# A change to a kernel

A Trainium2 kernel in raw Bass. Each change is traced through the code before it is run; then its result is given, and at the end why.

## The inputs

From the reference program:

~~~python
kernel_name = 'mk_flamingo_gated_d1_seqx_r8_662c69'
~~~

The reference program's inputs, by name, type and shape:

~~~text
x: float32 [16, 128, 256]
ctx_2048: float32 [16, 128, 256]
g_xattn: float32 [1]
g_ffn: float32 [1]
L0_xattn_Wq: float32 [256, 256]
L0_xattn_bq: float32 [256]
L0_xattn_Wkv: float32 [256, 512]
L0_xattn_bkv: float32 [512]
L0_xattn_Wp: float32 [256, 256]
L0_xattn_bp: float32 [256]
L0_ffn_router_w: float32 [32, 256]
L0_ffn_expert_bias: float32 [32]
L0_ffn_gate_w: float32 [32, 128, 256]
L0_ffn_up_w: float32 [32, 128, 256]
L0_ffn_down_w: float32 [32, 256, 128]
L0_ffn_shared_gate_w: float32 [128, 256]
L0_ffn_shared_up_w: float32 [128, 256]
L0_ffn_shared_down_w: float32 [256, 128]
~~~

## The kernel

This version passes the check below.

~~~python
from contextlib import ExitStack
import numpy as np
import concourse.bass as bass
from concourse import mybir
ALU = mybir.AluOpType
ACT = mybir.ActivationFunctionType
AX = mybir.AxisListType
F32 = mybir.dt.float32
BF16 = mybir.dt.bfloat16
F16 = mybir.dt.float16
U8 = mybir.dt.uint8
U16 = mybir.dt.uint16
P = 128
ROUND = 1.5 * 2.0 ** 23
OFFSET = 1024.0
class Stage:
    def __init__(self, sem, step=1):
        self.sem, self.step, self.count = sem, step, 0
    def mark(self, instruction):
        instruction.then_inc(self.sem, self.step)
        self.count += self.step
        return self.sem, self.count
class Engine:
    def __init__(self, eng):
        self.eng, self.seen = eng, {}
    def need(self, *steps):
        for step in steps:
            if step is None:
                continue
            sem, value = step
            if self.seen.get(id(sem), 0) < value:
                self.seen[id(sem)] = value
                self.eng.wait_ge(sem, value)
        return self.eng
def build(nc, io):
    T, D = io["x"].shape
    H, HD = 16, D // 16
    E, S4 = io["router_wT"].shape[1], 4
    I = io["gateT"].shape[2]
    NT, C = T // P, D // P
    PAIRS = H // 2
    NE = E + 1
    LN255 = float(np.log(np.float64(255.0)))
    with ExitStack() as ctx:
        scopes = [ctx]
        def sb(name, shape, dt=F32):
            return scopes[-1].enter_context(nc.sbuf_tensor(name, shape, dt))
        def open_scope():
            scopes.append(ExitStack())
        def close_scope():
            scopes.pop().close()
        def stage(name, step=1):
            return Stage(ctx.enter_context(nc.semaphore(name)), step)
        pe, dve, act, pool, sp = (Engine(e) for e in (nc.tensor, nc.vector, nc.scalar, nc.gpsimd, nc.sync))
        x_sb = sb("x_sb", [P, NT, D])
        xn = sb("xn", [P, NT, D])
        xT = sb("xT", [P, C, T])
        cT = sb("cT", [P, C, T])
        wq = sb("wq", [P, C, D])
        wkv = sb("wkv", [P, C, 2 * D])
        wp = sb("wp", [P, C, D])
        rows = sb("rows", [1, 3 * D + 2])
        bv = sb("bv", [P, C])
        wr = sb("wr", [P, C, E])
        eb = sb("eb", [1, E])
        ones = sb("ones", [1, P])
        ident = sb("ident", [P, P])
        ident_b = sb("ident_b", [P, P], BF16)
        ident_h = sb("ident_h", [P, P], F16)
        gates = sb("gates", [P, 2])
        less_offset = sb("less_offset", [P, 1])
        S_ps = ctx.enter_context(nc.psum_tensor("S_ps", [P, 3, 2, 512], F32))
        T_ps = ctx.enter_context(nc.psum_tensor("T_ps", [P, 1, 512], F32))
        O_ps = ctx.enter_context(nc.psum_tensor("O_ps", [P, 2, D], F32))
        ld_x = stage("ld_x", 16)
        ld_w = stage("ld_w", 16)
        ld_c = stage("ld_c", 16)
        ld_l = stage("ld_l", 16)
        got_x = ld_x.mark(nc.sync.dma_start(x_sb[:], io["x"].rearrange("(n p) d -> p n d", p=P)))
        for src, dst in ((io["wq"], wq), (io["wkv"], wkv)):
            got_w = ld_w.mark(nc.sync.dma_start(dst[:], src.rearrange("(c p) d -> p c d", p=P)))
        got_w = ld_w.mark(nc.sync.dma_start(rows[:], io["rows"]))
        got_w = ld_w.mark(nc.sync.dma_start(bv[:], io["bv"]))
        got_c = ld_c.mark(nc.scalar.dma_start(cT[:], io["ctxT"].rearrange("(c p) t -> p c t", p=P)))
        got_l = ld_l.mark(nc.scalar.dma_start(wp[:], io["wp"].rearrange("(c p) d -> p c d", p=P)))
        got_l = ld_l.mark(nc.scalar.dma_start(wr[:], io["router_wT"].rearrange("(c p) e -> p c e", p=P)))
        got_l = ld_l.mark(nc.scalar.dma_start(eb[:], io["expert_bias"]))
        consts = stage("consts")
        made = consts.mark(nc.gpsimd.memset(ident[:], 0.0))
        pool.need(made)
        made = consts.mark(nc.gpsimd.affine_select(out=ident[:], in_=ident[:], compare_op=ALU.not_equal, fill=1.0,
                                                   base=0, pattern=[[-1, P]], channel_multiplier=1))
        pool.need(made)
        consts.mark(nc.gpsimd.tensor_copy(ident_b[:], ident[:]))
        consts.mark(nc.gpsimd.tensor_copy(ident_h[:], ident[:]))
        consts.mark(nc.gpsimd.memset(less_offset[:], -OFFSET))
        got_const = consts.mark(nc.gpsimd.memset(ones[:], 1.0))
        chain = stage("chain")
        def then(instruction):
            dve.need(chain.mark(instruction))
        root_s = stage("root_s")
        def inverse_root(out, var, tmp, y, n):
            then(nc.vector.tensor_scalar(tmp, var, 1e-5, None, ALU.add))
            act.need((chain.sem, chain.count))
            got = root_s.mark(nc.scalar.activation(y, tmp, ACT.Sqrt))
            dve.need(got)
            then(nc.vector.reciprocal(out, y))
            then(nc.vector.tensor_tensor(out, out, tmp, ALU.mult))
            then(nc.vector.tensor_tensor(out, out, y, ALU.add))
            then(nc.vector.tensor_scalar(out, out, 0.5, None, ALU.mult))
            then(nc.vector.reciprocal(out, out))
        stats = sb("stats", [P, NT, 6])
        mv = sb("mv", [P, NT, 2])
        rstd = sb("rstd", [P, NT])
        root_t = sb("root_t", [P, NT])
        root_y = sb("root_y", [P, NT])
        normed = stage("normed")
        def layer_norm():
            for n in range(NT):
                ins = nc.vector.bn_stats(stats[:, n, :], x_sb[:, n, :])
            then(ins)
            for n in range(NT):
                ins = nc.vector.bn_aggr(mv[:, n, :], stats[:, n, :])
            then(ins)
            inverse_root(rstd[:], mv[:, :, 1], root_t[:], root_y[:], NT)
            steps = []
            for n in range(NT):
                steps.append(normed.mark(nc.vector.tensor_scalar(xn[:, n, :], x_sb[:, n, :], mv[:, n, 0:1],
                                                                 rstd[:, n:n + 1], ALU.subtract, ALU.mult)))
            return steps
        turned = stage("turned")
        turned_out = stage("turned_out")
        free = {}
        def bank(k):
            return S_ps[:, k // 2, k % 2, :]
        def turn(src, dst, ready):
            out = []
            for g in range(NT // 2):
                k = g % 2
                pe.need(got_const, ready[2 * g], ready[2 * g + 1], free.get(k))
                for c in range(C):
                    for n in range(2):
                        ins = nc.tensor.transpose(bank(k)[:, (2 * c + n) * P:(2 * c + n + 1) * P],
                                                  src[:, 2 * g + n, c * P:(c + 1) * P], ident[:])
                got = turned.mark(ins)
                act.need(got)
                step = turned_out.mark(nc.scalar.copy(dst[:, :, 2 * g * P:(2 * g + 2) * P],
                                                      bank(k).rearrange("p (c t) -> p c t", c=C)))
                free[k] = step
                out.append(step)
            return out
        dve.need(got_x)
        steps = layer_norm()
        xT_steps = turn(xn, xT, steps)
        open_scope()
        qT = sb("qT", [P, PAIRS, T], BF16)
        kT = sb("kT", [P, PAIRS, T], BF16)
        v_int = sb("v_int", [P, NT, D], BF16)
        sq = sb("sq", [P, NT, H])
        neg_sq = sb("neg_sq", [P, NT, H])
        open_scope()
        vT = sb("vT", [P, C, T])
        proj = stage("proj")
        q4 = sb("q4", [P, 2, 2, H, 4, HD], BF16)
        quant = sb("quant", [P, 2, H, HD])
        kfull = sb("kfull", [P, 2, H, HD])
        rest1 = sb("rest1", [P, 2, H, HD])
        amax = sb("amax", [P, 2, H])
        rec = sb("rec", [P, 2, H])
        sk = sb("sk", [P, 2, H])
        then(nc.vector.memset(q4[:], 0.0))
        ready4 = stage("ready4")
        turn4 = stage("turn4")
        out4 = stage("out4")
        buf4_free = [None, None]
        def heads(row, w, w0, src, src_steps, scale, dst, keep_scale, split, count):
            for g in range(NT // 2):
                k = 2 + g % 2
                b = g % 2
                pe.need(src_steps[g], got_w, got_const, free.get(k))
                for n in range(2):
                    o = bank(k)[:, n * D:(n + 1) * D]
                    for c in range(C):
                        nc.tensor.matmul(o, src[:, c, (2 * g + n) * P:(2 * g + n + 1) * P], w[:, c, w0:w0 + D],
                                         start=(c == 0), stop=False)
                    ins = nc.tensor.matmul(o, ones[:], rows[:, row * D:(row + 1) * D], start=False, stop=True)
                dve.need(proj.mark(ins))
                ps = bank(k).rearrange("p (n h d) -> p n h d", n=2, h=H)
                then(nc.vector.tensor_reduce(amax[:], ps, AX.X, ALU.max, apply_absolute_value=True))
                s = keep_scale[:, 2 * g:2 * g + 2, :] if keep_scale is not None else sk[:]
                then(nc.vector.tensor_scalar(s, amax[:], scale / 127.0, 1e-8, ALU.mult, ALU.max))
                then(nc.vector.reciprocal(rec[:], s))
                if scale != 1.0:
                    then(nc.vector.tensor_scalar(rec[:], rec[:], scale, None, ALU.mult))
                rb = rec[:].unsqueeze(3).broadcast_to([P, 2, H, HD])
                ins = nc.vector.tensor_tensor(quant[:], ps, rb, ALU.mult)
                then(ins)
                free[k] = (chain.sem, chain.count)
                then(nc.vector.tensor_scalar(quant[:], quant[:], 127.0, -127.0, ALU.min, ALU.max))
                dve.need(buf4_free[b])
                if not split:
                    for n in range(2):
                        ins = nc.vector.tensor_scalar(q4[:, b, n, :, 0:3, :],
                                                      quant[:, n].unsqueeze(2).broadcast_to([P, H, 3, HD]),
                                                      ROUND, ROUND, ALU.add, ALU.subtract)
                else:
                    then(nc.vector.tensor_scalar(quant[:], quant[:], ROUND, ROUND, ALU.add, ALU.subtract))
                    sb_ = sk[:].unsqueeze(3).broadcast_to([P, 2, H, HD])
                    then(nc.vector.tensor_tensor(kfull[:], quant[:], sb_, ALU.mult))
                    hi, mid, lo = (q4[:, b, :, :, j, :] for j in range(3))
                    then(nc.vector.tensor_copy(hi, kfull[:]))
                    then(nc.vector.tensor_tensor(rest1[:], kfull[:], hi, ALU.subtract))
                    then(nc.vector.tensor_copy(mid, rest1[:]))
                    ins = nc.vector.tensor_tensor(lo, rest1[:], mid, ALU.subtract)
                step = ready4.mark(ins)
                for n in range(2):
                    k2 = 4 + n
                    pe.need(step, free.get(k2))
                    tb = bank(k2).bitcast(BF16)
                    for pair in range(PAIRS):
                        ins = nc.tensor.transpose(tb[:, pair * P:(pair + 1) * P],
                                                  q4[:, b, n, 2 * pair:2 * pair + 2, :, :].rearrange("p h s d -> p (h s d)"),
                                                  ident_b[:])
                    act.need(turn4.mark(ins))
                    t0 = (2 * g + n) * P
                    free[k2] = out4.mark(nc.scalar.copy(dst[:, :, t0:t0 + P],
                                                        tb.rearrange("p (c t) -> p c t", c=PAIRS)))
                buf4_free[b] = (turn4.sem, turn4.count)
            return (out4.sem, out4.count)
        k_ready = heads(1, wkv, 0, cT, [got_c] * 8, 1.0, kT, None, True, 0)
        q_ready = heads(0, wq, 0, xT, xT_steps, 0.25, qT, sq, False, 1)
        then(nc.vector.tensor_scalar(neg_sq[:], sq[:], -1.0, None, ALU.mult))
        vproj = stage("vproj")
        vout = stage("vout")
        for c in range(C):
            for t in range(T // 512):
                k = t % 2
                pe.need(free.get(k))
                for d in range(C):
                    ins = nc.tensor.matmul(bank(k), wkv[:, d, D + c * P:D + (c + 1) * P],
                                           cT[:, d, t * 512:(t + 1) * 512], start=(d == 0), stop=(d == C - 1))
                act.need(vproj.mark(ins))
                free[k] = vout.mark(nc.scalar.activation(vT[:, c, t * 512:(t + 1) * 512], bank(k), ACT.Identity,
                                                         bias=bv[:, c:c + 1]))
        dve.need((vout.sem, vout.count))
        vmax = sb("vmax", [P, C])
        sv = sb("sv", [P, C])
        rv = sb("rv", [P, C])
        vTi = sb("vTi", [P, C, T], BF16)
        then(nc.vector.tensor_reduce(vmax[:], vT[:], AX.X, ALU.max, apply_absolute_value=True))
        then(nc.vector.tensor_scalar(sv[:], vmax[:], 1.0 / 127.0, 1e-8, ALU.mult, ALU.max))
        then(nc.vector.reciprocal(rv[:], sv[:]))
        for c in range(C):
            ins = nc.vector.tensor_scalar(vT[:, c, :], vT[:, c, :], rv[:, c:c + 1], 127.0, ALU.mult, ALU.min)
        then(ins)
        then(nc.vector.tensor_scalar(vT[:], vT[:], -127.0, ROUND, ALU.max, ALU.add))
        ins = nc.vector.tensor_scalar(vTi[:], vT[:], ROUND, None, ALU.subtract)
        v_round = ready4.mark(ins)
        dve.need(got_l)
        for c in range(C):
            ins = nc.vector.tensor_scalar(wp[:, c, :], wp[:, c, :], sv[:, c:c + 1], None, ALU.mult)
        then(ins)
        wp_scaled = (chain.sem, chain.count)
        for g in range(NT // 4):
            k = 2 + g % 2
            pe.need(v_round, free.get(k))
            tb = bank(k).bitcast(BF16)
            for n in range(4):
                for c in range(C):
                    ins = nc.tensor.transpose(tb[:, (2 * n + c) * P:(2 * n + c + 1) * P],
                                              vTi[:, c, (4 * g + n) * P:(4 * g + n + 1) * P], ident_b[:])
            act.need(turn4.mark(ins))
            free[k] = out4.mark(nc.scalar.copy(v_int[:, 4 * g:4 * g + 4, :], tb.rearrange("p (n d) -> p n d", n=4)))
        v_ready = (out4.sem, out4.count)
        close_scope()
        NB_E = 2
        words = sb("words", [P, NB_E, T], U16)
        pT = sb("pT", [P, 2, 2, T // 2], BF16)
        hmax = sb("hmax", [P, 4, 2])
        nbias = sb("nbias", [P, 4, 1])
        nb_t = sb("nb_t", [P, 4, 1])
        psums = sb("psums", [P, NT, H, 2])
        norm = sb("norm", [P, NT, H])
        pool.need(q_ready, k_ready, v_ready, wp_scaled)
        filled = consts.mark(nc.gpsimd.memset(words[:], 0x6400))
        heads_out = xn
        s_mm, s_max, s_bias, s_exp = stage("s_mm"), stage("s_max"), stage("s_bias"), stage("s_exp")
        s_turn, s_evac, s_pv, s_norm = stage("s_turn"), stage("s_evac"), stage("s_pv"), stage("s_norm")
        U = NT * H
        score, expd, turnd, evac, pvd, biasd = {}, {}, {}, {}, {}, {}
        normd = {}
        bytes_of = words[:].bitcast(U8).rearrange("p b (t two) -> p b t two", two=2)
        word_f16 = words[:].bitcast(F16)
        t_bank = T_ps[:, 0, :].bitcast(F16)
        def do_scores(u, half):
            t, h = divmod(u, H)
            j = 2 * u + half
            pe.need(k_ready, q_ready, expd.get(j - 3), free.get(2 * (j % 3)), free.get(2 * (j % 3) + 1))
            r = 64 * (h % 2)
            for m in range(2):
                k0 = (2 * half + m) * 512
                ins = nc.tensor.matmul(S_ps[:, j % 3, m, :], qT[r:r + 64, h // 2, t * P:(t + 1) * P],
                                       kT[r:r + 64, h // 2, k0:k0 + 512], start=True, stop=True)
            score[j] = s_mm.mark(ins)
        def do_max(u, half):
            j = 2 * u + half
            dve.need(score[j], biasd.get(u - 4))
            s_max.mark(nc.vector.tensor_reduce(hmax[:, u % 4, half:half + 1], S_ps[:, j % 3, :, :], AX.XY, ALU.max))
        def do_bias(u):
            t, h = divmod(u, H)
            dve.need((s_max.sem, s_max.count), expd.get(2 * (u - 4) + 1))
            then(nc.vector.scalar_tensor_tensor(out=nb_t[:, u % 4, :], in0=hmax[:, u % 4, 0:1],
                                                scalar=hmax[:, u % 4, 1:2], in1=neg_sq[:, t, h:h + 1],
                                                op0=ALU.max, op1=ALU.mult))
            biasd[u] = s_bias.mark(nc.vector.tensor_scalar(nbias[:, u % 4, :], nb_t[:, u % 4, :], LN255, None, ALU.add))
        def do_exp(u, half):
            t, h = divmod(u, H)
            j = 2 * u + half
            act.need(biasd[u], filled, turnd.get((u - NB_E, half)))
            expd[j] = s_exp.mark(nc.scalar.activation(
                bytes_of[:, u % NB_E, half * (T // 2):(half + 1) * (T // 2), 0:1],
                S_ps[:, j % 3, :, :].rearrange("p m (n o) -> p (m n) o", o=1), ACT.Exp,
                bias=nbias[:, u % 4, :], scale=sq[:, t, h:h + 1], accum_out=psums[:, t, h, half:half + 1]))
        def do_turn(u, half):
            pe.need(expd[2 * u + half], evac.get((u, 0)) if half else evac.get((u - 1, 1)))
            for m in range(NT // 2):
                k0 = (half * (NT // 2) + m) * P
                ins = nc.tensor.transpose(t_bank[:, m * P:(m + 1) * P], word_f16[:, u % NB_E, k0:k0 + P], ident_h[:])
            turnd[u, half] = s_turn.mark(ins)
        def do_evac(u, half):
            e = act if half == 0 else dve
            e.need(turnd[u, half], pvd.get((u - 2, half)))
            o = pT[:, u % 2, half, :]
            if half == 0:
                ins = nc.scalar.activation(o, t_bank, ACT.Identity, bias=less_offset[:])
            else:
                ins = nc.vector.tensor_scalar(o, t_bank, OFFSET, None, ALU.subtract)
            evac[u, half] = (s_evac if half else s_evac0).mark(ins)
        s_evac0 = stage("s_evac0")
        def do_pv(u, half):
            t, h = divmod(u, H)
            pe.need(evac[u, half], v_ready, normd.get(t - 1))
            for m in range(NT // 2):
                kt = half * (NT // 2) + m
                ins = nc.tensor.matmul(O_ps[:, t % 2, h * HD:(h + 1) * HD], pT[:, u % 2, half, m * P:(m + 1) * P],
                                       v_int[:, kt, h * HD:(h + 1) * HD], start=(kt == 0), stop=(kt == NT - 1))
            pvd[u, half] = s_pv.mark(ins)
        def do_norm(t):
            dve.need(pvd[t * H + H - 1, 1], expd[2 * (t * H + H - 1) + 1])
            n = norm[:, t, :]
            then(nc.vector.tensor_tensor(n, psums[:, t, :, 0], psums[:, t, :, 1], ALU.add))
            then(nc.vector.reciprocal(n, n))
            then(nc.vector.tensor_scalar(n, n, 1e-8, None, ALU.max))
            normd[t] = s_norm.mark(nc.vector.tensor_tensor(
                heads_out[:, t, :].rearrange("p (h d) -> p h d", h=H), O_ps[:, t % 2, :].rearrange("p (h d) -> p h d", h=H),
                n.unsqueeze(2).broadcast_to([P, H, HD]), ALU.mult))
        for i in range(U + 2):
            a, b = i - 1, i - 2
            if i < U:
                do_scores(i, 0)
            if 0 <= a < U:
                do_exp(a, 0)
            if i < U:
                do_max(i, 0)
            if b >= 0:
                do_turn(b, 1)
                do_evac(b, 1)
                do_pv(b, 0)
            if i < U:
                do_scores(i, 1)
                do_max(i, 1)
                do_bias(i)
            if 0 <= a < U:
                do_turn(a, 0)
                do_exp(a, 1)
                do_evac(a, 0)
            if b >= 0:
                do_pv(b, 1)
                if b % H == H - 1:
                    do_norm(b // H)
        close_scope()
        open_scope()
        for k in range(6):
            free[k] = expd[2 * U - 1]
        hT = cT
        hT_steps = turn(heads_out, hT, [normd[t] for t in range(NT)])
        s_gate = stage("s_gate")
        pe.need(expd[2 * U - 1], evac[U - 1, 1])
        ins = nc.tensor.matmul(T_ps[:, 0, 0:2], ones[:], rows[:, 3 * D:3 * D + 2], start=True, stop=True)
        act.need(s_gate.mark(ins))
        gate_step = s_gate.mark(nc.scalar.activation(gates[:], T_ps[:, 0, 0:2], ACT.Tanh))
        dve.need(gate_step)
        pe.need(wp_scaled)
        s_res = stage("s_res")
        for g in range(NT // 2):
            k = 2 + g % 2
            pe.need(hT_steps[g], free.get(k))
            for n in range(2):
                o = bank(k)[:, n * D:(n + 1) * D]
                for c in range(C):
                    nc.tensor.matmul(o, hT[:, c, (2 * g + n) * P:(2 * g + n + 1) * P], wp[:, c, :],
                                     start=(c == 0), stop=False)
                ins = nc.tensor.matmul(o, ones[:], rows[:, 2 * D:3 * D], start=False, stop=True)
            dve.need(proj.mark(ins))
            xo = x_sb[:, 2 * g:2 * g + 2, :].rearrange("p n d -> p (n d)")
            free[k] = s_res.mark(nc.vector.scalar_tensor_tensor(out=xo, in0=bank(k), scalar=gates[:, 0:1], in1=xo,
                                                                op0=ALU.mult, op1=ALU.add))
        dve.need((s_res.sem, s_res.count), (turned.sem, turned.count))
        steps = layer_norm()
        x2_steps = turn(xn, xT, steps)
        lg = sb("lg", [P, NT, E])
        sc = sb("sc", [P, NT, E])
        t1 = sb("t1", [P, NT, E])
        t2 = sb("t2", [P, NT, E])
        SENT = -3.0e38
        choose = sb("choose", [P, NT, E + 8])
        chosen = sb("chosen", [P, NT, E + 8])
        top = sb("top", [P, NT, 8])
        prob = sb("prob", [P, NT, NE])
        psum1 = sb("psum1", [P, NT])
        bank_lg = bank(4)
        s_lg = stage("s_lg")
        pe.need(got_l, free.get(4))
        for n in range(NT):
            pe.need(x2_steps[n // 2])
            for c in range(C):
                ins = nc.tensor.matmul(bank_lg[:, n * E:(n + 1) * E], xT[:, c, n * P:(n + 1) * P], wr[:, c, :],
                                       start=(c == 0), stop=(c == C - 1))
        lg_done = s_lg.mark(ins)
        pe.need(free.get(5))
        ins = nc.tensor.matmul(bank(5)[:, 0:E], ones[:], eb[:], start=True, stop=True)
        eb_done = s_lg.mark(ins)
        dve.need(eb_done)
        ps_lg = bank_lg.rearrange("p (n e) -> p n e", n=NT)
        then(nc.vector.tensor_copy(lg[:], ps_lg))
        then(nc.vector.tensor_scalar(t1[:], lg[:], -1.0, None, ALU.mult))
        then(nc.vector.tensor_tensor(t1[:], lg[:], t1[:], ALU.min))
        act.need((chain.sem, chain.count))
        s_rt = stage("s_rt")
        act.need(s_rt.mark(nc.scalar.activation(t2[:], t1[:], ACT.Exp)))
        got = s_rt.mark(nc.scalar.activation(t1[:], t2[:], ACT.Ln, bias=1.0))
        dve.need(got)
        then(nc.vector.scalar_tensor_tensor(out=t1[:], in0=lg[:], scalar=0.0, in1=t1[:], op0=ALU.max, op1=ALU.add))
        act.need((chain.sem, chain.count))
        got = s_rt.mark(nc.scalar.activation(t2[:], t1[:], ACT.Sqrt))
        dve.need(got)
        then(nc.vector.tensor_scalar(t2[:], t2[:], 1e-18, None, ALU.max))
        then(nc.vector.reciprocal(sc[:], t2[:]))
        then(nc.vector.tensor_tensor(sc[:], sc[:], t1[:], ALU.mult))
        then(nc.vector.tensor_tensor(sc[:], sc[:], t2[:], ALU.add))
        then(nc.vector.tensor_scalar(sc[:], sc[:], 0.5, None, ALU.mult))
        then(nc.vector.memset(choose[:], SENT))
        then(nc.vector.tensor_tensor(choose[:, :, 0:E], sc[:], bank(5)[:, 0:E].unsqueeze(1).broadcast_to([P, NT, E]),
                                     ALU.add))
        for n in range(NT):
            ins = nc.vector.max(top[:, n, :], choose[:, n, :])
        then(ins)
        then(nc.vector.memset(top[:, :, S4:8], SENT))
        for n in range(NT):
            ins = nc.vector.match_replace(chosen[:, n, :], top[:, n, :], choose[:, n, :], 2.0 * -1.5e38)
        then(ins)
        then(nc.vector.tensor_tensor(prob[:, :, 0:E], chosen[:, :, 0:E], choose[:, :, 0:E], ALU.not_equal))
        then(nc.vector.tensor_tensor(prob[:, :, 0:E], prob[:, :, 0:E], sc[:], ALU.mult))
        then(nc.vector.tensor_reduce(psum1[:], prob[:, :, 0:E], AX.X, ALU.add))
        then(nc.vector.tensor_scalar(psum1[:], psum1[:], 1e-20, None, ALU.add))
        then(nc.vector.reciprocal(psum1[:], psum1[:]))
        then(nc.vector.tensor_scalar(psum1[:], psum1[:], 0.5, None, ALU.mult))
        then(nc.vector.tensor_tensor(prob[:, :, 0:E], prob[:, :, 0:E],
                                     psum1[:].unsqueeze(2).broadcast_to([P, NT, E]), ALU.mult))
        then(nc.vector.memset(prob[:, :, E:NE], 0.5))
        probs_step = (chain.sem, chain.count)
        probT = sb("probT", [NE, T])
        s_pt = stage("s_pt")
        for g in range(4):
            k = g % 2
            pe.need(probs_step, free.get(k))
            for n in range(4):
                ins = nc.tensor.transpose(bank(k)[0:NE, n * P:(n + 1) * P], prob[:, 4 * g + n, :], ident[:])
            act.need(turned.mark(ins))
            free[k] = s_pt.mark(nc.scalar.copy(probT[:, 512 * g:512 * (g + 1)], bank(k)[0:NE, :]))
        sp.need((s_pt.sem, s_pt.count))
        st_p = stage("st_p", 16)
        probs_stored = st_p.mark(nc.sync.dma_start(io["prob_scratch"], probT[:]))
        TB = 1024
        NSUB = TB // 512
        NTB = TB // P
        WB = 3
        HB = 2
        wg_sb = sb("wg_sb", [P, WB, C, I])
        wu_sb = sb("wu_sb", [P, WB, C, I])
        wd_sb = sb("wd_sb", [P, WB, D])
        pb_sb = sb("pb_sb", [P, WB, TB])
        gc = sb("gc", [P, 2, 512])
        uc = sb("uc", [P, 2, 512])
        th = sb("th", [P, 2, 512])
        gp = sb("gp", [P, 2, 512])
        hid = sb("hid", [P, HB, TB])
        ld_e = [stage(f"ld_e{n}", 16) for n in range(WB)]
        s_gu, s_gc, s_uc, s_th, s_gp, s_st, s_hid, s_dn = (
            stage(n) for n in ("s_gu", "s_gc", "s_uc", "s_th", "s_gp", "s_st", "s_hid", "s_dn"))
        def out_tile(n):
            if n < 4:
                return bank(4 + n // 2)[:, (n % 2) * D:(n % 2 + 1) * D]
            if n < 6:
                return T_ps[:, 0, (n % 2) * D:(n % 2 + 1) * D]
            return O_ps[:, n % 2, :]
        result = [sb(f"result{n}", [P, D]) for n in range(NTB)]
        st_o = stage("st_o", 16)
        s_fin = stage("s_fin")
        sp.need(probs_stored)
        act.need(probs_stored)
        gu_ready, gc_d, uc_d, gp_d, hid_d, dn_d, th_d, st_d = {}, {}, {}, {}, {}, {}, {}, {}
        fin = []
        items = [(b, e) for b in range(T // TB) for e in range(NE)]
        def load(i):
            b, e = items[i]
            w = i % WB
            sp.need(dn_d.get(i - WB), gp_d.get((i - WB, NSUB - 1)))
            ld_e[w].mark(nc.sync.dma_start(wg_sb[:, w], io["gateT"][e].rearrange("(c p) i -> p c i", p=P)))
            ld_e[w].mark(nc.sync.dma_start(wu_sb[:, w], io["upT"][e].rearrange("(c p) i -> p c i", p=P)))
            ld_e[w].mark(nc.sync.dma_start(wd_sb[:, w], io["downT"][e]))
            return ld_e[w].mark(nc.sync.dma_start(pb_sb[:, w], io["prob_scratch"][e:e + 1, b * TB:(b + 1) * TB]
                                                  .broadcast_to([P, TB])))
        loaded = {i: load(i) for i in range(WB)}
        def gate_up(i, s):
            b, e = items[i]
            j = NSUB * i + s
            t0 = b * TB + s * 512
            pe.need(loaded[i], gc_d.get(j - 2), uc_d.get(j - 2), free.get(j % 2), free.get(2 + j % 2))
            for w, o in ((wg_sb, bank(j % 2)), (wu_sb, bank(2 + j % 2))):
                for c in range(C):
                    ins = nc.tensor.matmul(o, w[:, i % WB, c, :], xT[:, c, t0:t0 + 512], start=(c == 0), stop=(c == C - 1))
            gu_ready[j] = s_gu.mark(ins)
        def hidden(i, s):
            j = NSUB * i + s
            q = j % 2
            dve.need(gu_ready[j], gp_d.get((i - 1, s)) if NSUB == 2 else None, th_d.get(j - 2))
            gc_d[j] = s_gc.mark(nc.vector.tensor_scalar(gc[:, q, :], bank(q), 7.0, -7.0, ALU.min, ALU.max))
            uc_d[j] = s_uc.mark(nc.vector.tensor_scalar(uc[:, q, :], bank(2 + q), 7.0, -7.0, ALU.min, ALU.max))
            act.need(gc_d[j], st_d.get(j - 2))
            th_d[j] = s_th.mark(nc.scalar.activation(th[:, q, :], gc[:, q, :], ACT.Tanh, scale=0.5))
            pool.need(loaded[i], gc_d[j], st_d.get(j - 2))
            gp_d[i, s] = s_gp.mark(nc.gpsimd.tensor_tensor(gp[:, q, :], gc[:, q, :], pb_sb[:, i % WB, s * 512:(s + 1) * 512],
                                                           ALU.mult))
            dve.need(th_d[j], gp_d[i, s])
            st_d[j] = s_st.mark(nc.vector.scalar_tensor_tensor(out=gp[:, q, :], in0=th[:, q, :], scalar=1.0,
                                                               in1=gp[:, q, :], op0=ALU.add, op1=ALU.mult))
            dve.need(st_d[j], uc_d[j], dn_d.get(i - HB))
            hid_d[i, s] = s_hid.mark(nc.vector.tensor_tensor(hid[:, i % HB, s * 512:(s + 1) * 512], gp[:, q, :],
                                                             uc[:, q, :], ALU.mult))
        def down(i):
            b, e = items[i]
            if e == 0 and b > 0:
                pe.need(fin[-1])
            if i == 0:
                pe.need(*(free.get(k) for k in (4, 5)), gate_step, eb_done, probs_step, lg_done)
            for n in range(NTB):
                pe.need(hid_d[i, n * P // 512])
                ins = nc.tensor.matmul(out_tile(n), hid[:, i % HB, n * P:(n + 1) * P], wd_sb[:, i % WB, :],
                                       start=(e == 0 and n % 2 == 0), stop=(e == NE - 1), skip_group_check=True)
            dn_d[i] = s_dn.mark(ins)
        def finish(b):
            for n in range(NTB):
                r = result[n]
                t = b * NTB + n
                dve.need(dn_d[b * NE + NE - 1], (st_o.sem, 16 * NTB * b) if b else None)
                fin.append(s_fin.mark(nc.vector.scalar_tensor_tensor(out=r[:], in0=out_tile(n), scalar=gates[:, 1:2],
                                                                     in1=x_sb[:, t, :], op0=ALU.mult, op1=ALU.add)))
                act.need(fin[-1])
                st_o.mark(nc.scalar.dma_start(io["out"].rearrange("(n p) d -> n p d", p=P)[t], r[:]))
        for i in range(len(items) + 1):
            if i < len(items):
                for s in range(NSUB):
                    gate_up(i, s)
            if i > 0:
                down(i - 1)
                if i - 1 + WB < len(items):
                    loaded[i - 1 + WB] = load(i - 1 + WB)
            if i > 0 and items[i - 1][1] == NE - 1:
                finish(items[i - 1][0])
            if i < len(items):
                for s in range(NSUB):
                    hidden(i, s)
        sp.need((st_o.sem, st_o.count), probs_stored)
        act.need((st_o.sem, st_o.count))
        close_scope()
def kernel(x, ctx_2048, g_xattn, g_ffn, L0_xattn_Wq, L0_xattn_bq, L0_xattn_Wkv, L0_xattn_bkv, L0_xattn_Wp,
           L0_xattn_bp, L0_ffn_router_w, L0_ffn_expert_bias, L0_ffn_gate_w, L0_ffn_up_w, L0_ffn_down_w,
           L0_ffn_shared_gate_w, L0_ffn_shared_up_w, L0_ffn_shared_down_w):
    import concourse.bacc as bacc
    from concourse.bass_utils import run_bass_kernel_spmd as run
    n = np.asarray
    D = x.shape[-1]
    bkv = n(L0_xattn_bkv)
    arrays = {
        "x": n(x).reshape(-1, D),
        "ctxT": n(ctx_2048).reshape(-1, D).T,
        "wq": n(L0_xattn_Wq), "wkv": n(L0_xattn_Wkv), "wp": n(L0_xattn_Wp),
        "rows": np.concatenate([n(L0_xattn_bq), bkv[:D], n(L0_xattn_bp), n(g_xattn).reshape(1),
                                n(g_ffn).reshape(1)])[None, :],
        "bv": bkv[D:].reshape(-1, 128).T,
        "router_wT": n(L0_ffn_router_w).T,
        "expert_bias": n(L0_ffn_expert_bias)[None, :],
        "gateT": np.concatenate([n(L0_ffn_gate_w), n(L0_ffn_shared_gate_w)[None]]).transpose(0, 2, 1),
        "upT": np.concatenate([n(L0_ffn_up_w), n(L0_ffn_shared_up_w)[None]]).transpose(0, 2, 1),
        "downT": np.concatenate([n(L0_ffn_down_w), n(L0_ffn_shared_down_w)[None]]).transpose(0, 2, 1),
    }
    arrays = {k: np.ascontiguousarray(a) for k, a in arrays.items()}
    nc = bacc.Bacc("TRN2", target_bir_lowering=False, num_devices=1)
    io = {k: nc.dram_tensor(f"in_{k}", a.shape, mybir.dt.from_np(a.dtype), kind="ExternalInput").ap()
          for k, a in arrays.items()}
    T = arrays["x"].shape[0]
    io["out"] = nc.dram_tensor("out_y", (T, D), F32, kind="ExternalOutput").ap()
    io["prob_scratch"] = nc.dram_tensor("prob_scratch", (arrays["gateT"].shape[0], T), F32, kind="Internal").ap()
    build(nc, io)
    r = run(nc, [{f"in_{k}": a for k, a in arrays.items()}], core_ids=[0])
    return r.results[0]["out_y"].reshape(x.shape)
~~~

## The check

Each version is built for the chip and then run in the instruction-level simulator with its race detector on. The run must end, and the outputs must be finite and agree with the reference within bounds. A version can fail by a data race, a semaphore race, a deadlock, NaN or inf, wrong values, a read of memory that it has not written, or a refusal by the build. The simulator fills memory that was never written with NaN and refuses most reads of bytes that still belong to an earlier tile. The race detector takes semaphore waits and drains, with what follows from them, as order. Queue order serves between TensorE's matmuls and transposes, except in the row-tile case below; on another engine it does not order a compute instruction's write after an earlier compute instruction's read, whatever the distance. It also counts as data races, when nothing orders them, two engines on one PSUM bank and 32-partition quadrant, reads included; two matmuls from different row tiles of one tiling mode into one bank and quadrant; and two Pool instructions in which different Q7 cores both read or both write the same 16 partitions, the cores being counted from each operand's start partition. A wait on an engine's compute instruction covers its earlier compute instructions. Most reads of SBUF or PSUM bytes last written under another tensor's name are refused, padding included.

## Change 1, to the kernel above

~~~diff
--- before.py
+++ after.py
@@ -54,8 +54,6 @@
         pe, dve, act, pool, sp = (Engine(e) for e in (nc.tensor, nc.vector, nc.scalar, nc.gpsimd, nc.sync))
         x_sb = sb("x_sb", [P, NT, D])
         xn = sb("xn", [P, NT, D])
-        xT = sb("xT", [P, C, T])
-        cT = sb("cT", [P, C, T])
         wq = sb("wq", [P, C, D])
         wkv = sb("wkv", [P, C, 2 * D])
         wp = sb("wp", [P, C, D])
@@ -68,10 +66,19 @@
         ident_b = sb("ident_b", [P, P], BF16)
         ident_h = sb("ident_h", [P, P], F16)
         gates = sb("gates", [P, 2])
-        less_offset = sb("less_offset", [P, 1])
-        S_ps = ctx.enter_context(nc.psum_tensor("S_ps", [P, 3, 2, 512], F32))
-        T_ps = ctx.enter_context(nc.psum_tensor("T_ps", [P, 1, 512], F32))
-        O_ps = ctx.enter_context(nc.psum_tensor("O_ps", [P, 2, D], F32))
+        banks = ctx.enter_context(nc.psum_tensor("banks", [P, 8, 512], F32))
+        open_scope()
+        qT = sb("qT", [P, H, T], BF16)
+        kT = sb("kT", [P, PAIRS, T], BF16)
+        v_int = sb("v_int", [P, NT, D], BF16)
+        v_corr = sb("v_corr", [P, NT // 2, D], F16)
+        minus_offset = sb("minus_offset", [P, P], F16)
+        sq = sb("sq", [P, NT, H])
+        neg_sq = sb("neg_sq", [P, NT, H])
+        open_scope()
+        xT = sb("xT", [P, C, T])
+        cT = sb("cT", [P, C, T])
+        vT = xn[:].rearrange("p n d -> p (n d)").rearrange("p (c t) -> p c t", c=C)
         ld_x = stage("ld_x", 16)
         ld_w = stage("ld_w", 16)
         ld_c = stage("ld_c", 16)
@@ -93,8 +100,10 @@
         pool.need(made)
         consts.mark(nc.gpsimd.tensor_copy(ident_b[:], ident[:]))
         consts.mark(nc.gpsimd.tensor_copy(ident_h[:], ident[:]))
-        consts.mark(nc.gpsimd.memset(less_offset[:], -OFFSET))
         got_const = consts.mark(nc.gpsimd.memset(ones[:], 1.0))
+        zeroed = consts.mark(nc.gpsimd.memset(qT[:], 0.0))
+        consts.mark(nc.gpsimd.memset(v_corr[:], 0.0))
+        consts_all = consts.mark(nc.gpsimd.memset(minus_offset[:], -OFFSET))
         chain = stage("chain")
         def then(instruction):
             dve.need(chain.mark(instruction))
@@ -132,7 +141,7 @@
         turned_out = stage("turned_out")
         free = {}
         def bank(k):
-            return S_ps[:, k // 2, k % 2, :]
+            return banks[:, k, :]
         def turn(src, dst, ready):
             out = []
             for g in range(NT // 2):
@@ -152,14 +161,6 @@
         dve.need(got_x)
         steps = layer_norm()
         xT_steps = turn(xn, xT, steps)
-        open_scope()
-        qT = sb("qT", [P, PAIRS, T], BF16)
-        kT = sb("kT", [P, PAIRS, T], BF16)
-        v_int = sb("v_int", [P, NT, D], BF16)
-        sq = sb("sq", [P, NT, H])
-        neg_sq = sb("neg_sq", [P, NT, H])
-        open_scope()
-        vT = sb("vT", [P, C, T])
         proj = stage("proj")
         q4 = sb("q4", [P, 2, 2, H, 4, HD], BF16)
         quant = sb("quant", [P, 2, H, HD])
@@ -223,8 +224,13 @@
                                                   ident_b[:])
                     act.need(turn4.mark(ins))
                     t0 = (2 * g + n) * P
-                    free[k2] = out4.mark(nc.scalar.copy(dst[:, :, t0:t0 + P],
-                                                        tb.rearrange("p (c t) -> p c t", c=PAIRS)))
+                    tb = tb.rearrange("p (c t) -> p c t", c=PAIRS)
+                    if split:
+                        free[k2] = out4.mark(nc.scalar.copy(dst[:, :, t0:t0 + P], tb))
+                    else:
+                        act.need(zeroed)
+                        nc.scalar.copy(dst[0:64, 0:H:2, t0:t0 + P], tb[0:64])
+                        free[k2] = out4.mark(nc.scalar.copy(dst[64:P, 1:H:2, t0:t0 + P], tb[64:P]))
                 buf4_free[b] = (turn4.sem, turn4.count)
             return (out4.sem, out4.count)
         k_ready = heads(1, wkv, 0, cT, [got_c] * 8, 1.0, kT, None, True, 0)
@@ -239,22 +245,22 @@
                 for d in range(C):
                     ins = nc.tensor.matmul(bank(k), wkv[:, d, D + c * P:D + (c + 1) * P],
                                            cT[:, d, t * 512:(t + 1) * 512], start=(d == 0), stop=(d == C - 1))
-                act.need(vproj.mark(ins))
+                act.need(vproj.mark(ins), (turned.sem, turned.count))
                 free[k] = vout.mark(nc.scalar.activation(vT[:, c, t * 512:(t + 1) * 512], bank(k), ACT.Identity,
                                                          bias=bv[:, c:c + 1]))
         dve.need((vout.sem, vout.count))
         vmax = sb("vmax", [P, C])
         sv = sb("sv", [P, C])
         rv = sb("rv", [P, C])
-        vTi = sb("vTi", [P, C, T], BF16)
-        then(nc.vector.tensor_reduce(vmax[:], vT[:], AX.X, ALU.max, apply_absolute_value=True))
+        vTi = xT[:].bitcast(BF16)[:, :, 0:T]
+        then(nc.vector.tensor_reduce(vmax[:], vT, AX.X, ALU.max, apply_absolute_value=True))
         then(nc.vector.tensor_scalar(sv[:], vmax[:], 1.0 / 127.0, 1e-8, ALU.mult, ALU.max))
         then(nc.vector.reciprocal(rv[:], sv[:]))
         for c in range(C):
             ins = nc.vector.tensor_scalar(vT[:, c, :], vT[:, c, :], rv[:, c:c + 1], 127.0, ALU.mult, ALU.min)
         then(ins)
-        then(nc.vector.tensor_scalar(vT[:], vT[:], -127.0, ROUND, ALU.max, ALU.add))
-        ins = nc.vector.tensor_scalar(vTi[:], vT[:], ROUND, None, ALU.subtract)
+        then(nc.vector.tensor_scalar(vT, vT, -127.0, ROUND, ALU.max, ALU.add))
+        ins = nc.vector.tensor_scalar(vTi, vT, ROUND, None, ALU.subtract)
         v_round = ready4.mark(ins)
         dve.need(got_l)
         for c in range(C):
@@ -272,123 +278,137 @@
             act.need(turn4.mark(ins))
             free[k] = out4.mark(nc.scalar.copy(v_int[:, 4 * g:4 * g + 4, :], tb.rearrange("p (n d) -> p n d", n=4)))
         v_ready = (out4.sem, out4.count)
+        ones_b = sb("ones_b", [P, 2], BF16)
+        vs_hi = sb("vs_hi", [2, 512], F16)
+        vs_lo = sb("vs_lo", [2, 512])
+        then(nc.vector.memset(ones_b[:], 1.0))
+        dve.need(got_const, consts_all)
+        pe.need((chain.sem, chain.count), v_ready)
+        for g in range(NT // 4):
+            k = 2 + g % 2
+            pe.need(free.get(k))
+            for n in range(4):
+                ins = nc.tensor.matmul(bank(k)[0:2, (n // 2) * D:(n // 2 + 1) * D], ones_b[:], v_int[:, 4 * g + n, :],
+                                       start=(n % 2 == 0), stop=(n % 2 == 1))
+            dve.need(turn4.mark(ins))
+            sums = bank(k)[0:2, :]
+            then(nc.vector.tensor_copy(vs_hi[:], sums))
+            then(nc.vector.tensor_tensor(vs_lo[:], sums, vs_hi[:], ALU.subtract))
+            free[k] = (chain.sem, chain.count)
+            then(nc.vector.tensor_scalar(vs_lo[:], vs_lo[:], ident[0:2, 1:2], None, ALU.mult))
+            then(nc.vector.scalar_tensor_tensor(out=v_corr[0:2, 2 * g:2 * g + 2, :].rearrange("p n d -> p (n d)"),
+                                                in0=vs_hi[:], scalar=ident[0:2, 0:1], in1=vs_lo[:],
+                                                op0=ALU.mult, op1=ALU.add))
+        v_ready2 = (chain.sem, chain.count)
         close_scope()
-        NB_E = 2
-        words = sb("words", [P, NB_E, T], U16)
-        pT = sb("pT", [P, 2, 2, T // 2], BF16)
-        hmax = sb("hmax", [P, 4, 2])
-        nbias = sb("nbias", [P, 4, 1])
-        nb_t = sb("nb_t", [P, 4, 1])
+        NB = 3
+        words = sb("words", [P, NB, T], U16)
+        pT = sb("pT", [P, NB, NT, P], F16)
+        MR = 8
+        hmax = sb("hmax", [P, MR, 4])
+        htwo = sb("htwo", [P, MR, 2])
+        nb_t = sb("nb_t", [P, MR, 1])
+        nbias = sb("nbias", [P, MR, 1])
         psums = sb("psums", [P, NT, H, 2])
         norm = sb("norm", [P, NT, H])
-        pool.need(q_ready, k_ready, v_ready, wp_scaled)
+        pool.need(q_ready, k_ready, v_ready, wp_scaled, v_ready2)
         filled = consts.mark(nc.gpsimd.memset(words[:], 0x6400))
         heads_out = xn
-        s_mm, s_max, s_bias, s_exp = stage("s_mm"), stage("s_max"), stage("s_bias"), stage("s_exp")
-        s_turn, s_evac, s_pv, s_norm = stage("s_turn"), stage("s_evac"), stage("s_pv"), stage("s_norm")
+        s_mm, s_max, s_two, s_neg, s_bias, s_exp = (stage(n) for n in ("s_mm", "s_max", "s_two", "s_neg", "s_bias", "s_exp"))
+        s_sc, s_pv, s_norm = stage("s_sc"), stage("s_pv"), stage("s_norm")
+        s_turn = [stage(f"s_turn{n}", 16) for n in range(NB)]
         U = NT * H
-        score, expd, turnd, evac, pvd, biasd = {}, {}, {}, {}, {}, {}
-        normd = {}
+        scored, maxd, scored2, expd, turnd, pvd, biasd, normd = ({} for _ in range(8))
         bytes_of = words[:].bitcast(U8).rearrange("p b (t two) -> p b t two", two=2)
         word_f16 = words[:].bitcast(F16)
-        t_bank = T_ps[:, 0, :].bitcast(F16)
-        def do_scores(u, half):
+        def score(out, u, k0):
             t, h = divmod(u, H)
-            j = 2 * u + half
-            pe.need(k_ready, q_ready, expd.get(j - 3), free.get(2 * (j % 3)), free.get(2 * (j % 3) + 1))
-            r = 64 * (h % 2)
-            for m in range(2):
-                k0 = (2 * half + m) * 512
-                ins = nc.tensor.matmul(S_ps[:, j % 3, m, :], qT[r:r + 64, h // 2, t * P:(t + 1) * P],
-                                       kT[r:r + 64, h // 2, k0:k0 + 512], start=True, stop=True)
-            score[j] = s_mm.mark(ins)
-        def do_max(u, half):
-            j = 2 * u + half
-            dve.need(score[j], biasd.get(u - 4))
-            s_max.mark(nc.vector.tensor_reduce(hmax[:, u % 4, half:half + 1], S_ps[:, j % 3, :, :], AX.XY, ALU.max))
+            return nc.tensor.matmul(out, qT[:, h, t * P:(t + 1) * P], kT[:, h // 2, k0:k0 + 512], start=True, stop=True)
+        def do_scores_max(u, m):
+            j = 4 * u + m
+            pe.need(k_ready, q_ready, maxd.get(j - 3), free.get(j % 3))
+            scored[j] = s_mm.mark(score(bank(j % 3), u, m * 512))
+        def do_max(u, m):
+            j = 4 * u + m
+            dve.need(scored[j], biasd.get(u - MR))
+            maxd[j] = s_max.mark(nc.vector.tensor_reduce(hmax[:, u % MR, m:m + 1], bank(j % 3), AX.X, ALU.max))
         def do_bias(u):
             t, h = divmod(u, H)
-            dve.need((s_max.sem, s_max.count), expd.get(2 * (u - 4) + 1))
-            then(nc.vector.scalar_tensor_tensor(out=nb_t[:, u % 4, :], in0=hmax[:, u % 4, 0:1],
-                                                scalar=hmax[:, u % 4, 1:2], in1=neg_sq[:, t, h:h + 1],
-                                                op0=ALU.max, op1=ALU.mult))
-            biasd[u] = s_bias.mark(nc.vector.tensor_scalar(nbias[:, u % 4, :], nb_t[:, u % 4, :], LN255, None, ALU.add))
+            r = u % MR
+            pool.need(maxd[4 * u + 3], expd.get(2 * (u - MR) + 1), q_ready)
+            pool.need(s_two.mark(nc.gpsimd.tensor_scalar(htwo[:, r, :], hmax[:, r, 0:2], hmax[:, r, 2:3],
+                                                         hmax[:, r, 3:4], ALU.max, ALU.max)))
+            pool.need(s_neg.mark(nc.gpsimd.tensor_scalar(nb_t[:, r, :], htwo[:, r, 0:1], htwo[:, r, 1:2],
+                                                         neg_sq[:, t, h:h + 1], ALU.max, ALU.mult)))
+            biasd[u] = s_bias.mark(nc.gpsimd.tensor_scalar(nbias[:, r, :], nb_t[:, r, :], LN255, None, ALU.add))
+        def do_scores_exp(u, half):
+            j = 2 * u + half
+            pe.need(expd.get(j - 2), free.get(3 + 2 * (j % 2)), free.get(4 + 2 * (j % 2)))
+            for m in range(2):
+                ins = score(bank(3 + 2 * (j % 2) + m), u, (2 * half + m) * 512)
+            scored2[j] = s_sc.mark(ins)
         def do_exp(u, half):
             t, h = divmod(u, H)
             j = 2 * u + half
-            act.need(biasd[u], filled, turnd.get((u - NB_E, half)))
+            b0 = 3 + 2 * (j % 2)
+            act.need(scored2[j], biasd[u], filled, turnd.get(u - NB))
             expd[j] = s_exp.mark(nc.scalar.activation(
-                bytes_of[:, u % NB_E, half * (T // 2):(half + 1) * (T // 2), 0:1],
-                S_ps[:, j % 3, :, :].rearrange("p m (n o) -> p (m n) o", o=1), ACT.Exp,
-                bias=nbias[:, u % 4, :], scale=sq[:, t, h:h + 1], accum_out=psums[:, t, h, half:half + 1]))
-        def do_turn(u, half):
-            pe.need(expd[2 * u + half], evac.get((u, 0)) if half else evac.get((u - 1, 1)))
-            for m in range(NT // 2):
-                k0 = (half * (NT // 2) + m) * P
-                ins = nc.tensor.transpose(t_bank[:, m * P:(m + 1) * P], word_f16[:, u % NB_E, k0:k0 + P], ident_h[:])
-            turnd[u, half] = s_turn.mark(ins)
-        def do_evac(u, half):
-            e = act if half == 0 else dve
-            e.need(turnd[u, half], pvd.get((u - 2, half)))
-            o = pT[:, u % 2, half, :]
-            if half == 0:
-                ins = nc.scalar.activation(o, t_bank, ACT.Identity, bias=less_offset[:])
-            else:
-                ins = nc.vector.tensor_scalar(o, t_bank, OFFSET, None, ALU.subtract)
-            evac[u, half] = (s_evac if half else s_evac0).mark(ins)
-        s_evac0 = stage("s_evac0")
-        def do_pv(u, half):
+                bytes_of[:, u % NB, half * (T // 2):(half + 1) * (T // 2), 0:1],
+                banks[:, b0:b0 + 2, :].rearrange("p m (n o) -> p (m n) o", o=1), ACT.Exp,
+                bias=nbias[:, u % MR, :], scale=sq[:, t, h:h + 1], accum_out=psums[:, t, h, half:half + 1]))
+        def do_turn(u):
+            sp.need(expd[2 * u + 1], pvd.get(u - NB))
+            turnd[u] = s_turn[u % NB].mark(nc.sync.dma_start_transpose(pT[:, u % NB, :, :], word_f16[:, u % NB, :]))
+        def do_pv(u):
             t, h = divmod(u, H)
-            pe.need(evac[u, half], v_ready, normd.get(t - 1))
-            for m in range(NT // 2):
-                kt = half * (NT // 2) + m
-                ins = nc.tensor.matmul(O_ps[:, t % 2, h * HD:(h + 1) * HD], pT[:, u % 2, half, m * P:(m + 1) * P],
-                                       v_int[:, kt, h * HD:(h + 1) * HD], start=(kt == 0), stop=(kt == NT - 1))
-            pvd[u, half] = s_pv.mark(ins)
+            cols = slice(h * HD, (h + 1) * HD)
+            pe.need(turnd[u], v_ready, v_ready2, normd.get(t - 1))
+            for kt in range(NT):
+                ins = nc.tensor.matmul(bank(7)[:, cols], pT[:, u % NB, kt, :], v_int[:, kt, cols],
+                                       start=(kt == 0), stop=(kt == NT - 1))
+                if kt % 2 == 0:
+                    nc.tensor.matmul(bank(7)[:, cols], minus_offset[:], v_corr[:, kt // 2, cols], start=False, stop=False)
+            pvd[u] = s_pv.mark(ins)
         def do_norm(t):
-            dve.need(pvd[t * H + H - 1, 1], expd[2 * (t * H + H - 1) + 1])
+            dve.need(pvd[t * H + H - 1], expd[2 * (t * H + H - 1) + 1])
             n = norm[:, t, :]
             then(nc.vector.tensor_tensor(n, psums[:, t, :, 0], psums[:, t, :, 1], ALU.add))
             then(nc.vector.reciprocal(n, n))
             then(nc.vector.tensor_scalar(n, n, 1e-8, None, ALU.max))
             normd[t] = s_norm.mark(nc.vector.tensor_tensor(
-                heads_out[:, t, :].rearrange("p (h d) -> p h d", h=H), O_ps[:, t % 2, :].rearrange("p (h d) -> p h d", h=H),
+                heads_out[:, t, :].rearrange("p (h d) -> p h d", h=H), bank(7)[:, 0:D].rearrange("p (h d) -> p h d", h=H),
                 n.unsqueeze(2).broadcast_to([P, H, HD]), ALU.mult))
-        for i in range(U + 2):
-            a, b = i - 1, i - 2
+        LAG_X, LAG_V = 2, 5
+        for i in range(U + LAG_V):
+            a, v = i - LAG_X, i - LAG_V
+            for half in range(2):
+                if i < U:
+                    for m in range(2 * half, 2 * half + 2):
+                        do_scores_max(i, m)
+                        do_max(i, m)
+                if 0 <= a < U:
+                    do_scores_exp(a, half)
+                    do_exp(a, half)
             if i < U:
-                do_scores(i, 0)
-            if 0 <= a < U:
-                do_exp(a, 0)
-            if i < U:
-                do_max(i, 0)
-            if b >= 0:
-                do_turn(b, 1)
-                do_evac(b, 1)
-                do_pv(b, 0)
-            if i < U:
-                do_scores(i, 1)
-                do_max(i, 1)
                 do_bias(i)
             if 0 <= a < U:
-                do_turn(a, 0)
-                do_exp(a, 1)
-                do_evac(a, 0)
-            if b >= 0:
-                do_pv(b, 1)
-                if b % H == H - 1:
-                    do_norm(b // H)
+                do_turn(a)
+            if v >= 0:
+                do_pv(v)
+                if v % H == H - 1:
+                    do_norm(v // H)
         close_scope()
         open_scope()
-        for k in range(6):
+        for k in range(7):
             free[k] = expd[2 * U - 1]
-        hT = cT
+        hT = sb("hT", [P, C, T])
+        xT = sb("x2T", [P, C, T])
         hT_steps = turn(heads_out, hT, [normd[t] for t in range(NT)])
         s_gate = stage("s_gate")
-        pe.need(expd[2 * U - 1], evac[U - 1, 1])
-        ins = nc.tensor.matmul(T_ps[:, 0, 0:2], ones[:], rows[:, 3 * D:3 * D + 2], start=True, stop=True)
+        pe.need(expd[2 * U - 1])
+        ins = nc.tensor.matmul(bank(6)[:, 0:2], ones[:], rows[:, 3 * D:3 * D + 2], start=True, stop=True)
         act.need(s_gate.mark(ins))
-        gate_step = s_gate.mark(nc.scalar.activation(gates[:], T_ps[:, 0, 0:2], ACT.Tanh))
+        gate_step = s_gate.mark(nc.scalar.activation(gates[:], bank(6)[:, 0:2], ACT.Tanh))
         dve.need(gate_step)
         pe.need(wp_scaled)
         s_res = stage("s_res")
@@ -499,11 +519,7 @@
         s_gu, s_gc, s_uc, s_th, s_gp, s_st, s_hid, s_dn = (
             stage(n) for n in ("s_gu", "s_gc", "s_uc", "s_th", "s_gp", "s_st", "s_hid", "s_dn"))
         def out_tile(n):
-            if n < 4:
-                return bank(4 + n // 2)[:, (n % 2) * D:(n % 2 + 1) * D]
-            if n < 6:
-                return T_ps[:, 0, (n % 2) * D:(n % 2 + 1) * D]
-            return O_ps[:, n % 2, :]
+            return bank(4 + n // 2)[:, (n % 2) * D:(n % 2 + 1) * D]
         result = [sb(f"result{n}", [P, D]) for n in range(NTB)]
         st_o = stage("st_o", 16)
         s_fin = stage("s_fin")
~~~

### Trace

1. The hunks, in order.
 - Allocation: `xT`, `cT` go to an inner scope. `S_ps`, `T_ps`, `O_ps` become `banks` [P,8,512]. `qT` grows to H planes; `v_corr`, `minus_offset` are new; `vT` is a view of `xn`.
 - Constants: Pool memsets of `qT`, `v_corr`, `minus_offset`; `less_offset` goes.
 - `bank`, and the old scope lines.
 - `heads`: the q evacuation splits in two.
 - V part: a wait on `turned`; `vTi` is a view of `xT`.
 - New sums into `v_corr`.
 - Attention: banks 0-2 for max, 3-6 for exp, 7 for PV; DMA transpose; bias on Pool.
 - Tail: new `hT`, `x2T`, gate in bank 6, `out_tile` in banks 4-7.

2. Space. T=2048, D=256, C=2, NT=16. Outer: 32768+2048+4096+2048+3080+8+12E+512+512+256+256+8 = 45592+12E. Middle: 65536+32768+8192+4096+256+1024+1024 = 112896. Inner: 32768+384+128+192+8192+6144+384+24+4+1024+2048 = 51292. The sum is 209780+12E. The logits share one bank, so 16E ≤ 512 and E ≤ 32, giving at most 210164 against about 212,800. About 2.6 KB is left for padding, so it fits, narrowly.

3. `stats`, `mv`, `rstd`, `root_t`, `root_y` are now taken in the inner scope, yet `layer_norm()` runs again after it closes. Are their bytes shared then? They lie 145664 bytes past the middle scope's start. The attention tensors take 12288+12288+128+64+32+32+2048+1024 = 27904 bytes where `xT`/`cT` (32768) stood, short of `stats`. The last scope holds `hT`, `x2T` (32768), router tiles, `probT` 8192, weights with I=128 (9216), `pb_sb` 12288, four 4096 tiles, `hid` 8192, results 8192: about 95 KB plus router tiles. It also stays below. Each use rewrites `stats` before reading it, under its own name. No overlap follows.

4. `vT` over `xn`. The PE reads `xn` in `turn`; ACT overwrites it. `act.need(vproj.mark(ins), (turned.sem, turned.count))` waits for all 8 turns. The DVE writes of `xn` precede through `normed`. The final `heads_out` writes by DVE follow its own chained reads. Ordered.

5. `vTi` over `xT`. The q projection reads `xT`; DVE waits `proj` for every group before it reaches the `vTi` write. The view takes 2048 of 4096 bf16 per plane, is written whole, and is read by the PE after `v_round` under the name `xT`.

6. q split. Even heads hold rows 0-63, odd heads 64-127, from the pair's (h s d) order. `dst[0:64, 0:H:2]` and `dst[64:P, 1:H:2]` have 8 planes each, matching `tb`. The other halves are zeros from Pool, awaited by `act.need(zeroed)`. The unmarked first copy is covered by the mark of the second. The 128-row contraction equals the old 64-row one, since half of `qT` is zero.

7. `v_corr`. Each half bank sums two tiles of `v_int`; M=2. The second group's start clears bits only after the first group has ended. `vs_hi` is the fp16 rounding, `vs_lo` the rest; `ident[0:2,0:1]` is (1,0) and `ident[0:2,1:2]` is (0,1), so row 0 gets hi and row 1 gets lo, both representable. DVE waits `consts_all` before overwriting the memset; `free[k]` is set after both PSUM reads. PE waits `v_ready2`, which also implies `minus_offset`.

8. Does the correction match? Words are 1024+byte in fp16. Plane kt//2 covers tiles kt and kt+1; it is added at even kt, eight times, with weight −1024. Total −1024·sum(v). All belong to the group opened at kt=0 and closed at 15. The PV product mixes F16 `pT` with BF16 `v_int`; the Trainium skill does not say that two 2-byte types may not be mixed, so a residual risk stays.

9. Max path. j=0,1,2 use banks 0,1,2; j=3 needs `maxd[0]`. DVE writes `hmax` slot u%8 after `biasd[u-8]`. Pool waits `maxd[4u+3]`: `htwo` = (max(h0,h2,h3), max(h1,h2,h3)), then their max times `neg_sq`, then LN255. Each Pool read of a Pool result has a wait. Reuse of `nb_t` and `nbias` waits `expd[2(u-8)+1]`, behind `biasd[u-8]`. `neg_sq` is covered by Pool's `v_ready2` wait.

10. Exp path. j even uses banks 3,4, odd 5,6; PE waits `expd[j-2]`, plus the old `free`. `act.need(scored2[j], biasd[u], filled, turnd.get(u - NB))` protects word slot u%3 from the DMA read.

11. Transposes. Dtype is 2-byte, destination SBUF, issued from SP, 128 partitions: this meets the Trainium skill's page on DMA. [128,2048] into [128,16,128] gives key-in-tile on partitions, as PV indexes it. All come from one stream, so its corruption rule for two streams is not met. Could `s_turn` be met by two DMAs? One semaphore per slot; DMA u waits `pvd[u-3]`, whose PE waited the full 16 of u-3. First trips reach 16 on each, u=3 takes slot 0 to 32. No mixing. The 32-byte alignment of `words` and `pT` rests on the allocator, not printed.

12. Bank 7 is single now. PV of head 0 in t=1 waits `normd[0]`, so DVE's read is done; `do_norm(t)` waits `pvd` of head 15.

13. Deadlock. At i, `do_turn(i-2)` waits `pvd[i-5]`, issued in that iteration on PE. PE before it needs `expd` up to i-2, and those need `turnd[i-5]`, which needs `pvd[i-8]`. The chain goes back in time. The last trips U+2..U+4 only run PV for the remaining three units; `do_norm(15)` closes.

14. Tail. `free[0..6] = expd[2U-1]` implies `biasd[U-1]`, hence all `maxd`. `hT` overwrites `qT` bytes by ACT after a PE turn, hence after all PE score reads. The rebound `xT` is x2T, filled by the second `turn` before the router and `gate_up`. Down waits `gate_step`, `lg_done`, `eb_done`; bank 7 is clear through the `normd` waits.

15. No step gives a fault. The riskiest new access is the DMA read and rewrite of `words`/`pT`, closed by `turnd.get(u - NB)` and `pvd.get(u - NB)`. What remains is builder acceptance of the mixed-dtype matmul, the transpose shape and the tight space. The forecast is a pass.

Verdict before the run: it passes the check (chance of passing: 77 in 100).

### Result

The version failed with a data race.

~~~text
RaceCondition: Single-core race (core 0)
WRITE(pT) without proper synchronization with prior op READ(pT) which is PE instruction #489, but this WRITE is only synchronized with PE instructions through #488. The current op is SDMA packets on HWDGE queue of SP (qSPDynamicHW) engines 0,1,2,3,4,5,6,7,8,9,10,11,12,13,14,15 (#8 on engine 0).
Prior Instruction I-1370 :  PE Matmult wait:S[chain]>=161 out=[dt.float32@banks_set+3584:[[4096, 128], [1, 16]]] in=[dt.bfloat16@v_int_set:[[4096, 128], [1, 16]], dt.float16@pT_set:[[6144, 128], [1, 128]]] start_tensor_calc=True stop_tensor_calc=False tile_size=(128, 128) tile_position=(0, 0) 
Current Instruction I-1367 :  SP DmaTransposeAnt wait:S[s_exp]>=8 out=[dt.float16@pT_set:[[6144, 128], [128, 16], [1, 128]]] in=[dt.float16@words_set:[[6144, 128], [1, 2048]]] tile_src_rows=16 tile_src_cols=128  update:S[s_turn0]+=16
~~~

## Trying a fix

The current op is unit 3's transpose: it waits only `S[s_exp]>=8`, which is `expd[7]`, and writes slot 0 of `pT`. The prior op is unit 0's first PV matmul: `start_tensor_calc=True`, output at 3584 = 7*512, reading slot 0. In loop trip i the call `do_turn(a)`, a = i-2, stands before `do_pv(v)`, v = i-5 = a-3. So `pvd.get(u - NB)` is looked up one call before `pvd[u - NB]` is set; it returns None and `need` skips it. At i = 5 this drops the wait on `pvd[0]`, and every later trip repeats it. Steps 11 and 13 took that wait as present. A repair must set `pvd[a-3]` first. Moving `do_turn(a)` behind `do_pv(v)` does so without a fourth slot, for which little space is left.

~~~diff
--- before.py
+++ after.py
@@ -392,10 +392,10 @@
             if i < U:
                 do_bias(i)
-            if 0 <= a < U:
-                do_turn(a)
             if v >= 0:
                 do_pv(v)
                 if v % H == H - 1:
                     do_norm(v // H)
+            if 0 <= a < U:
+                do_turn(a)
         close_scope()
         open_scope()
~~~

`pvd[a-3]` now exists when `do_turn(a)` asks for it, so SP waits for the PV reads, and the slot's semaphore rises only after PE's wait on it. `do_pv(v)` needs `turnd[v]` from three trips earlier, and the other lookups name earlier calls, so no cycle appears. Space is unchanged. Left over are faults the race may have hidden, in the tail's reuse of bytes and banks or in the values; the orders there look closed. Chance of passing: 85 in 100.

The patched version passed the check.

The run confirms that with the reordered calls the check reports no race and the outputs agree; the patched version was not run on a chip. It cures the fault: the DMA now waits for the PV that frees its slot, an order three slots require, and nothing of the change is given up. "for which little space is left" is false: the attention tensors take 27904 bytes where 51292 stood, so the 8192 bytes of a fourth slot fit. "A repair must set `pvd[a-3]` first" is therefore too strict: with `NB = 4` the lookup names `pvd[a-4]`, stored one trip earlier.

## Why change 1 failed

A `.get` on a step dictionary is evaluated while the program is built, and `need` skips `None`; an entry stored later adds no wait. Before the change, `do_evac` asked for `pvd.get((u - 2, half))`, stored at least one iteration earlier. A chip can be harmed: by the Trainium skill's DMA page, semaphore waits happen only on the issuing sequencer, so a delayed PV(0) could read unit 3's probabilities. How often is not run.

The trace in hindsight. Step 11 went wrong: "DMA u waits `pvd[u-3]`, whose PE waited the full 16 of u-3." The `.get` was read as a wait without checking that the entry existed at the call.

Step 13 says "`do_turn(i-2)` waits `pvd[i-5]`, issued in that iteration on PE". Its first half is false of the failing version, which has no such wait; its second half is the needed fact, and the step used it only against deadlock. `LAG_X, LAG_V = 2, 5` differ by exactly `NB = 3`, so the order of calls within one iteration decides. The edge from `turnd[i-5]` to `pvd[i-8]` in step 13 did not exist in the failing version; the patched version has it, and the chain still goes back in time. Its "`expd` up to i-2" is one unit too far: `expd.get(j - 2)` in `do_scores_exp(i-2, …)` reaches only unit i-3.

Step 11's claim that `s_turn` is not mixed held even without the missing wait, for another reason: `do_exp(3, …)` waits `turnd[0]`, which is recorded by then. Step 15 repeats the false closure by `pvd.get(u - NB)`; its other closure, `turnd.get(u - NB)` for `words`, stands.

To carry over. When a software-pipelined loop guards buffer reuse with a dictionary `.get` that silently skips missing entries, check that, wherever the buffer has an earlier use, the entry is stored before the lookup runs, unless another wait already gives the order. Compare the stage lag with the slot count and the order of calls within one iteration.
